# A change to a kernel

A Trainium2 kernel in raw Bass. Each change is traced through the code before it is run; then its result is given, and at the end why.

## The inputs

From the reference program:

~~~python
kernel_name = 'mk_seq_postln_d1_jaxref_r4_cb6094'
_drawn_inputs = setup_inputs
def setup_inputs(seed: int=0):
    np.random.seed(seed)
    _w = jnp.asarray
    def _L0_attn_setup():
        import jax, jax.numpy as jnp
        import numpy as np
        B, T, D = (4, 1024, 256)
        def _rmsnorm(y, w):
            return y * jax.lax.rsqrt(jnp.mean(y * y, axis=-1, keepdims=True) + 1e-06) * w
        key = jax.random.key(seed)
        ks = jax.random.split(key, 6)
        std = np.sqrt(2.0 / D).astype(np.float32)
        return {'x': jax.random.normal(ks[0], (B, T, D), dtype=jnp.float32), 'Wr': jax.random.normal(ks[1], (D, D), dtype=jnp.float32) * std, 'Wk': jax.random.normal(ks[2], (D, D), dtype=jnp.float32) * std, 'Wv': jax.random.normal(ks[3], (D, D), dtype=jnp.float32) * std, 'Wo': jax.random.normal(ks[4], (D, D), dtype=jnp.float32) * std, 'decay': jnp.ones((D,), dtype=jnp.float32) * 0.99, 'ln_w': jnp.ones((D,), dtype=jnp.float32)}
    _L0_attn_in = _L0_attn_setup()
    def _L0_ffn_setup():
        import jax, jax.numpy as jnp
        import numpy as np
        def _binarize(w):
            alpha = jax.lax.stop_gradient(jnp.mean(jnp.abs(w), axis=1, keepdims=True))
            bw = alpha * jnp.sign(w)
            return w + jax.lax.stop_gradient(bw - w)
        key = jax.random.key(seed)
        k1, k2, k3, k4, k5 = jax.random.split(key, 5)
        D, H = (256, 1024)
        x = jax.random.normal(k1, (64, 196, D), dtype=jnp.float32)
        w1 = jax.random.normal(k2, (H, D), dtype=jnp.float32) * 0.02
        b1 = jax.random.normal(k3, (H,), dtype=jnp.float32) * 0.02
        w2 = jax.random.normal(k4, (D, H), dtype=jnp.float32) * 0.02
        b2 = jax.random.normal(k5, (D,), dtype=jnp.float32) * 0.02
        return {'x': x, 'w1': w1, 'b1': b1, 'w2': w2, 'b2': b2}
    _L0_ffn_in = _L0_ffn_setup()
    _d = {'L0_attn_x': _L0_attn_in['x'], 'L0_attn_Wr': _L0_attn_in['Wr'], 'L0_attn_Wk': _L0_attn_in['Wk'], 'L0_attn_Wv': _L0_attn_in['Wv'], 'L0_attn_Wo': _L0_attn_in['Wo'], 'L0_attn_decay': _L0_attn_in['decay'], 'L0_attn_ln_w': _L0_attn_in['ln_w'], 'L0_ffn_w1': _L0_ffn_in['w1'], 'L0_ffn_b1': _L0_ffn_in['b1'], 'L0_ffn_w2': _L0_ffn_in['w2'], 'L0_ffn_b2': _L0_ffn_in['b2']}
    _x0 = _d['L0_attn_x']
    _d['L0_attn_x'] = jax.random.normal(jax.random.fold_in(jax.random.key(seed), 1), (8, 2048, 256), dtype=_x0.dtype)
    del _x0
    return _d
def setup_inputs(seed=0):
    import zlib
    import numpy as np
    out = dict(_drawn_inputs(seed))
    spreads = {'L0_attn_decay': (0.9900000095367432, 0.2), 'L0_attn_ln_w': (1.0, 0.2)}
    factors = {'L0_ffn_b1': 8.0, 'L0_ffn_b2': 2.923}
    for name, (base, spread) in spreads.items():
        noise = np.random.default_rng([zlib.crc32(name.encode()), seed]).standard_normal(out[name].shape)
        drawn = base * np.exp(spread * noise) if base else spread * noise
        out[name] = jnp.asarray(drawn.astype(out[name].dtype))
    for name, factor in factors.items():
        out[name] = (out[name] * factor).astype(out[name].dtype)
    return out
~~~

## The kernel

This version passes the check below. Parts that the changes do not touch are left out, as marked.

~~~python
import concourse.bass as bass
from concourse import mybir
from contextlib import ExitStack
P = 128
# ... lines 5 to 11 stand in the diff
    CPB = T // CH
    NCH = B * CPB
    TT = CH // P
    DC = D // P
    HC = H // P
    TOP = 16384.0
    X1S = 2048.0
    YTOP = 32768.0
    HTOP = 32768.0
    TINY_ROOT = 1e-15
    TINY = 1e-30
    EPS_RMS, EPS_LN = 1e-6, 1e-5
    CLIP_SCALE, LOG_CLIP = 1e-10, 23.025850929940457
    CLIP_DEC = 1e-7
# ... lines 26 to 28 left out
    with ctx:
        def sb(name, shape, dt=fp32):
            return ctx.enter_context(nc.sbuf_tensor(name, shape, dt))
        def sem(name):
            return ctx.enter_context(nc.semaphore(name))
        ident = sb("ident", [P, P])
        ident16 = sb("ident16", [P, P], fp16)
        ones_col = sb("ones_col", [P, 1])
        ones_sq = sb("ones_sq", [P, P])
        ones_16 = sb("ones_16", [P, P], bf16)
        proj_hi = sb("proj_hi", [P, 3, DC, D], fp16)
        proj_lo = sb("proj_lo", [P, 3, DC, D], fp16)
        wo_hi = sb("wo_hi", [P, DC, D], fp16)
        wo_lo = sb("wo_lo", [P, DC, D], fp16)
        wo_inv = sb("wo_inv", [P, 1])
        w1T = sb("w1T", [P, DC, H], fp16)
# ... lines 45 to 49 left out
        decay_f = sb("decay_f", [P, DC, CH])
        clip_g = sb("clip_g", [P, DC, T])
        w_inv = sb("w_inv", [P, 3])
        proj_in = sb("proj_in", [P, 3, DC, D])
        wo_in = sb("wo_in", [P, DC, D])
        w1_in = sb("w1_in", [P, HC, D])
        w2_in = sb("w2_in", [P, DC, H])
        w1_sgn = sb("w1_sgn", [P, HC, D], fp16)
        w2_sgn = sb("w2_sgn", [P, DC, H], fp16)
        steps = sb("steps", [P, T])
        lnw_c = sb("lnw_c", [P, DC])
# ... lines 61 to 74 stand in the diff
        r_tanh = sb("r_tanh", [P, DC, CH])
        k_sb = sb("k_sb", [P, DC, CH])
        kvg = sb("kvg", [P, DC, CH])
        state = [sb(f"state{n}", [P, DC, CH]) for n in range(2)]
        y = sb("y", [P, DC, CH])
# ... lines 80 to 86 stand in the diff
        y_sq = sb("y_sq", [P, DC, CH])
        y_sqs = sb("y_sqs", [P, CH])
        ms = sb("ms", [P, TT])
# ... lines 90 to 97 left out
        x1_hi = sb("x1_hi", [P, DC, CH], fp16)
        x1_lo = sb("x1_lo", [P, DC, CH], fp16)
# ... lines 100 to 109 left out
        warm = sb("warm", [P, 1])
# ... lines 111 to 115 left out
        ps_o = ctx.enter_context(nc.psum_tensor("ps_o", [P, 2, CH], fp32))
        ps_f = ctx.enter_context(nc.psum_tensor("ps_f", [P, 2, CH], fp32))
        ps_r = ctx.enter_context(nc.psum_tensor("ps_r", [P, 3, CH], fp32))
        ps_s = ctx.enter_context(nc.psum_tensor("ps_s", [P, CH], fp32))
        f1_bank = [ps_f[:, 0, :], ps_f[:, 1, :], ps_r[:, 2, :]]
        NF = len(f1_bank)
# ... lines 122 to 148 stand in the diff
        s_ust, s_umv, s_uve, s_urstd = sem("ust_s"), sem("umv_s"), sem("uve_s"), sem("urstd_s")
        s_x1, s_t1, s_x1h, s_x1l = sem("x1_s"), sem("t1_s"), sem("x1h_s"), sem("x1l_s")
        s_hh_odd = sem("hh_odd_s")
        s_f1, s_gelu, s_hh, s_hl = sem("f1_s"), sem("gelu_s"), sem("hh_s"), sem("hl_s")
        s_f2, s_zt, s_t2, s_zadd = sem("f2_s"), sem("zt_s"), sem("t2_s"), sem("zadd_s")
        s_zst, s_zmv, s_zve, s_zrstd, s_zout = sem("zst_s"), sem("zmv_s"), sem("zve_s"), sem("zrstd_s"), sem("zout_s")
        s_zneg, s_zshift = sem("zneg_s"), sem("zshift_s")
# ... lines 156 to 195 left out
        def _(pe):
            def transposes(dst, src, c):
                for dc in range(DC):
                    for tt in range(TT):
# ... lines 200 to 220 stand in the diff
                            pe.wait_ge(s_gelu, HC * c - 2 * HC + 6)
# ... lines 222 to 228 stand in the diff
                                n += 1
                        last.then_inc(s_proj, 1)
# ... lines 231 to 250 stand in the diff
                        for yy, w in ((y_hi, wo_hi), (y_hi, wo_lo), (y_lo, wo_hi)):
                            last = nc.tensor.matmul(dst[:, tt, :], yy[:, dc, tt * P:(tt + 1) * P], w[:, dc, :],
                                                    start=(n == 0), stop=(n == 3 * DC - 1))
                            n += 1
                last.then_inc(s_o, 1)
            def T1(c, j, first):
                pe.wait_ge(s_x1, TT * c + TT)
                if not first:
                    pe.wait_ge(s_gelu, HC * c)
                transposes(ps_f, res[j], c).then_inc(s_t1, 1)
            def F1(c, left, tiles=range(HC)):
                pe.wait_ge(s_x1h, c + 1)
                pe.wait_ge(s_x1l, c + 1)
                for hc in tiles:
                    if hc == NF - 1:
                        pe.wait_ge(s_kvg, DC * c + DC * min(left, 2))
                    if hc >= NF:
                        pe.wait_ge(s_gelu, HC * c + hc - NF + 1)
                    for dc in range(DC):
                        for n, xx in enumerate((x1_hi, x1_lo)):
                            last = nc.tensor.matmul(f1_bank[hc % NF], w1T[:, dc, hc * P:(hc + 1) * P],
                                                    xx[:, dc, :], start=(dc == 0 and n == 0),
                                                    stop=(dc == DC - 1 and n == 1))
# ... lines 274 to 289 stand in the diff
                else:
                    pe.wait_ge(s_zadd, c)
                for half in range(2):
                    for dc in range(DC):
                        for hc in range(half * HC // 2, (half + 1) * HC // 2):
                            if dc == 0:
                                pe.wait_ge(s_hl, HC * c + hc + 1)
                            for n, hh in enumerate((hid_hi, hid_lo)):
                                last = nc.tensor.matmul(ps_o[:, dc, :], w2T[:, hc, dc * P:(dc + 1) * P],
                                                        hh[:, hc, :], start=(hc == 0 and n == 0),
                                                        stop=(hc == HC - 1 and n == 1))
                        if half:
                            last.then_inc(s_f2, 1)
            def T2(c):
                pe.wait_ge(s_zt, DC * c + DC)
                for tt in range(TT):
                    for dc in range(DC):
# ... lines 307 to 339 stand in the diff
                            last = nc.tensor.transpose(bank[:, h4 * D + dc * P:h4 * D + (dc + 1) * P],
# ... lines 341 to 364 stand in the diff
                F2(i, left)
                if left > 3:
                    TX(i + 3, b + (j + 3) // CPB, (j + 3) % CPB)
# ... lines 368 to 373 stand in the diff
                if left == 3:
                    F1(i + 1, left - 1, range(3, HC // 2))
                    O(i + 2, 2, last_chunk=True)
                    F1(i + 1, left - 1, range(HC // 2, HC))
                elif left > 1:
                    F1(i + 1, left - 1, range(3 if left > 2 else 2, HC))
                if left > 3:
                    O(i + 2, 2)
# ... lines 382 to 391 stand in the diff
                for ec in ecs:
                    act.wait_ge(s_proj, 6 * c + 3 * ec + 1)
                    nc.scalar.activation(r_tanh[:, ec, :], ps_r[:, 0, :], ACT.Tanh,
                                         scale=x_scl[:, j, 2:3]).then_inc(s_r, 1)
            def ysq(c, ecs=range(DC)):
                for ec in ecs:
                    act.wait_ge(s_y, 2 * c + ec + 1)
                    nc.scalar.activation(y_sq[:, ec, :], y[:, ec, :], ACT.Square,
                                         accum_out=bounds[:, ec:ec + 1]).then_inc(s_ysq, 1)
            def yh(c):
                act.wait_ge(s_yscl, c + 1)
                nc.scalar.activation(y_hi[:, :, :], y[:, :, :], ACT.Copy, scale=y_scl[:, :]).then_inc(s_yh, 1)
            def x1h(c):
                act.wait_ge(s_t1, c + 1)
                nc.scalar.activation(x1_hi[:, :, :], ps_f[:, :, :], ACT.Copy, scale=X1S).then_inc(s_x1h, 1)
            def gelu(c, tiles=range(HC)):
                for hc in tiles:
                    act.wait_ge(s_f1, HC * c + hc + 1)
                    nc.scalar.activation(hid[:, hc, :], f1_bank[hc % NF], ACT.Gelu,
                                         bias=b1c[:, hc:hc + 1],
                                         scale=f1_scale[:, hc:hc + 1]).then_inc(s_gelu, 1)
            def zt(c):
                for dc in range(DC):
                    act.wait_ge(s_f2, DC * c + dc + 1)
                    nc.scalar.activation(z_t[:, dc, :], ps_o[:, dc, :], ACT.Identity, bias=b2c[:, dc:dc + 1],
                                         scale=alpha2[:, dc:dc + 1]).then_inc(s_zt, 1)
            def norm2(c, j):
                act.wait_ge(s_zshift, c + 1)
                for tt in range(TT):
                    nc.scalar.activation(res[j][:, tt, :], res[j][:, tt, :], ACT.Identity,
                                         bias=z_shift[:, tt:tt + 1], scale=z_rstd[:, tt:tt + 1]).then_inc(s_zout, 1)
            def hh(c, part):
# ... lines 424 to 455 stand in the diff
                for hc in range(HC):
                    nc.scalar.activation(abs_w1[:, hc, :], w1_in[:, hc, :], ACT.Abs,
                                         accum_out=alpha1[:, hc:hc + 1]).then_inc(s_alpha, 1)
            def alphas2():
                act.wait_ge(s_w2_in, 16)
                for dc in range(DC):
                    nc.scalar.activation(abs_w2[:, dc, :], w2_in[:, dc, :], ACT.Abs,
                                         accum_out=alpha2[:, dc:dc + 1]).then_inc(s_alpha, 1)
# ... lines 464 to 499 stand in the diff
                act.wait_ge(s_alpha, HC + DC + 1)
            def step(i, b, j, left):
                if left > 2:
                    r_gates(i + 2, (j + 2) % CPB)
# ... lines 504 to 518 left out
                elif left > 1:
                    if left > 2:
                        yh(i + 2)
                    for part in tile_groups(left - 1):
                        gelu(i + 1, range(part.start, part.stop))
                        if part.start % 2 == 0:
                            hh(i + 1, part)
                norm2(i, j)
# ... lines 527 to 548 stand in the diff
                                        ALU.max).then_inc(s_yq2, 1)
            def kvs(c, j, ec):
                dve.wait_ge(s_xun, c + 1)
                dve.wait_ge(s_proj, 6 * c + 3 * ec + 2)
                nc.vector.scalar_tensor_tensor(out=k_sb[:, ec, :], in0=ps_r[:, 1, :], scalar=x_scl[:, j, 3:4],
                                               in1=clip_g[:, ec, j * CH:(j + 1) * CH], op0=ALU.mult,
                                               op1=ALU.mult).then_inc(s_kg, 1)
                dve.wait_ge(s_proj, 6 * c + 3 * ec + 3)
                dve.wait_ge(s_kg, DC * c + ec + 1)
                nc.vector.scalar_tensor_tensor(out=kvg[:, ec, :], in0=ps_r[:, 2, :], scalar=x_scl[:, j, 4:5],
                                               in1=k_sb[:, ec, :], op0=ALU.mult,
                                               op1=ALU.mult).then_inc(s_kvg, 1)
            def scans(c, j, ec):
                dve.wait_ge(s_kvg, DC * c + ec + 1)
                dve.wait_ge(s_r, DC * c + ec + 1)
                first = state[(j + 1) % 2][:, ec, CH - 1:CH] if j % CPB else 0.0
                nc.vector.tensor_tensor_scan(state[j % 2][:, ec, :], decay_f[:, ec, :], kvg[:, ec, :], first,
                                             ALU.mult, ALU.add).then_inc(s_scan, 1)
                dve.wait_ge(s_scan, 2 * c + ec + 1)
                nc.vector.scalar_tensor_tensor(out=y[:, ec, :], in0=r_tanh[:, ec, :], scalar=1.0,
                                               in1=state[j % 2][:, ec, :], op0=ALU.add,
                                               op1=ALU.mult).then_inc(s_y, 1)
# ... lines 571 to 626 left out
            chain = sem("dve_setup_chain")
            done = [0]
            def link(ins):
# ... lines 630 to 649 stand in the diff
                nc.vector.scalar_tensor_tensor(out=proj_lo[:, n].rearrange("p c e -> p (c e)"), in0=proj_bank[n],
# ... lines 651 to 670 stand in the diff
                link(nc.vector.reciprocal(w_scl[:, 3:4], w_max[:, 3:4]))
                nc.vector.tensor_scalar(lnw_scl[:, :], lnw_c[:, :], w_scl[:, 3:4], None, ALU.mult).then_inc(s_lnw, 1)
# ... lines 673 to 687 stand in the diff
                                                    in1=b1c[:, :], op0=ALU.mult, op1=ALU.max))
                link(nc.vector.tensor_tensor(hid_bound[:, 1, :], hid_bound[:, 0, :], alpha1[:, :], ALU.add))
# ... lines 690 to 737 stand in the diff
                    residual1(i + 1, (j + 1) % CPB, o_tok if left > 2 else o_last)
                if left == 2:
                    for part in parts[4:]:
# ... lines 741 to 775 left out
                if left > 4:
                    xmax(i + 4, b + 1, j)
# ... lines 778 to 803 stand in the diff
            def y_unscale(c):
                nc.gpsimd.tensor_tensor(y_inv[:, 0:1], y_q[:, 1:2], half_one[:, :], ALU.pow).then_inc(s_yinv, 1)
                pool.wait_ge(s_yinv, c + 1)
                nc.gpsimd.tensor_tensor(y_inv[:, 1:2], y_inv[:, 0:1], wo_inv[:, :], ALU.mult).then_inc(s_yinv2, 1)
            def ysqs(c):
                pool.wait_ge(s_ysq, 2 * c + 2)
                nc.gpsimd.tensor_tensor(y_sqs[:, :], y_sq[:, 0, :], y_sq[:, 1, :], ALU.add).then_inc(s_ysqs, 1)
# ... lines 811 to 847 left out
            for m in (ident, ident16):
                nc.gpsimd.affine_select(out=m[:, :], in_=m[:, :], compare_op=ALU.not_equal, fill=1.0, base=0,
                                        pattern=[[-1, P]], channel_multiplier=1).then_inc(s_ident, 1)
# ... lines 851 to 881 stand in the diff
                root_rms(1)
            def step(i, b, j, left):
# ... lines 884 to 925 left out
~~~

## The check

Each version is built for the chip and then run in the instruction-level simulator with its race detector on. The run must end, and the outputs must be finite and agree with the reference within bounds. A version can fail by a data race, a semaphore race, a deadlock, NaN or inf, wrong values, a read of memory that it has not written, or a refusal by the build. The simulator fills memory that was never written with NaN and refuses most reads of bytes that still belong to an earlier tile. The race detector takes semaphore waits and drains, with what follows from them, as order. Queue order serves between TensorE's matmuls and transposes, except in the row-tile case below; on another engine it does not order a compute instruction's write after an earlier compute instruction's read, whatever the distance. It also counts as data races, when nothing orders them, two engines on one PSUM bank and 32-partition quadrant, reads included; two matmuls from different row tiles of one tiling mode into one bank and quadrant; and two Pool instructions in which different Q7 cores both read or both write the same 16 partitions, the cores being counted from each operand's start partition. A wait on an engine's compute instruction covers its earlier compute instructions. Most reads of SBUF or PSUM bytes last written under another tensor's name are refused, padding included.

## Change 1, to the kernel above

~~~diff
--- before.py
+++ after.py
@@ -5,7 +5,6 @@
 def postln_layer_kernel(nc, x, Wr, Wk, Wv, Wo, decay, ln_w, w1, b1, w2, b2, out):
     fp32, fp16, bf16 = mybir.dt.float32, mybir.dt.float16, mybir.dt.bfloat16
     ALU, ACT, AX = mybir.AluOpType, mybir.ActivationFunctionType, mybir.AxisListType
-    RMAX = bass.bass_isa.ReduceOp.max
     B, T, D = x.shape
     H = w1.shape[0]
     CH = 512
@@ -61,14 +60,12 @@
         dec_c = sb("dec_c", [P, 3, DC])
         log_clip = sb("log_clip", [P, 1])
         w_max = sb("w_max", [P, 6])
-        w_amax = sb("w_amax", [P, 6])
         w_scl = sb("w_scl", [P, 6])
         lnw_scl = sb("lnw_scl", [P, DC])
         alpha1 = sb("alpha1", [P, HC])
         alpha2 = sb("alpha2", [P, DC])
         hid_bound = sb("hid_bound", [P, 2, HC])
         x_in = [sb(f"x_in{n}", [P, TT, D]) for n in range(CPB)]
-        x_max = sb("x_max", [P, CPB, 2])
         x_scl = sb("x_scl", [P, CPB, 5])
         x_hi = sb("x_hi", [P, DC, CH], fp16)
         x_lo = sb("x_lo", [P, DC, CH], fp16)
@@ -80,7 +77,6 @@
         y_hi = sb("y_hi", [P, DC, CH], fp16)
         y_lo = sb("y_lo", [P, DC, CH], fp16)
         bounds = sb("bounds", [P, DC + 1])
-        y_norm = sb("y_norm", [P, DC])
         y_q = sb("y_q", [P, 2])
         y_scl = sb("y_scl", [P, 1])
         y_inv = sb("y_inv", [P, 2])
@@ -122,27 +118,31 @@
         proj_bank = [ps_o[:, 0, :], ps_o[:, 1, :], ps_f[:, 0, :]]
         o_tok = ps_o[:, :, :].rearrange("p a (b d) -> p (a b) d", d=D)
         o_last = ps_r[:, 0:2, :].rearrange("p a (b d) -> p (a b) d", d=D)
+        x_bank, x_split = [ps_r, ps_o], [(x_hi, x_lo), (x1_hi, x1_lo)]
         ps_bounds = ps_s[:, TT:TT + DC + 1]
         bounds_16 = bounds[:, :].bitcast(bf16)[:, 1::2]
+        ps_wmax = ps_s[:, TT + DC + 1:TT + DC + 7]
+        ps_womax = ps_f[:, 0, 0:2]
+        w_max_16 = w_max[:, :].bitcast(bf16)[:, 1::2]
         s_proj_in = [sem(f"proj_in_s{n}") for n in range(3)]
         s_wo_in, s_w1_in, s_w2_in = (sem(n) for n in ("wo_in_s", "w1_in_s", "w2_in_s"))
-        s_small_in = sem("small_in_s")
+        s_small_in, s_decay_in = sem("small_in_s"), sem("decay_in_s")
         s_zeroed, s_ident, s_const = sem("zeroed_s"), sem("ident_s"), sem("const_s")
-        s_wmax, s_wamax = sem("wmax_s"), sem("wamax_s")
+        s_wmax, s_wsum = sem("wmax_s"), sem("wsum_s")
         s_setup_pe, s_setup_ev, s_setup_v, s_setup_a = (sem(n) for n in ("setup_pe", "setup_ev", "setup_v", "setup_a"))
-        s_sgn, s_wcopy, s_ready = sem("sgn_s"), sem("wcopy_s"), sem("weights_ready_s")
-        s_winv, s_wscl, s_proj_hi, s_alpha, s_clip = sem("winv_s"), sem("wscl_s"), sem("proj_hi_s"), sem("alpha_s"), sem("clip_s")
+        s_sgn, s_sgn2, s_wcopy, s_ready = sem("sgn_s"), sem("sgn2_s"), sem("wcopy_s"), sem("weights_ready_s")
+        s_winv, s_wscl, s_proj_hi, s_alpha = sem("winv_s"), sem("wscl_s"), sem("proj_hi_s"), sem("alpha_s")
+        s_clip = sem("clip_s")
         s_lnw, s_wo_hi = sem("lnw_s"), sem("wo_hi_s")
         s_passed = [sem("passed_pool_s"), sem("passed_dve_s")]
         s_x_in = [sem(f"x_in_s{n}") for n in range(CPB)]
         s_xmax, s_xscl, s_xun = sem("xmax_s"), sem("xscl_s"), sem("xun_s")
-        s_xamax = sem("xamax_s")
         s_xtmp = sem("xtmp_s")
         s_tx, s_xh, s_xl = sem("tx_s"), sem("xh_s"), sem("xl_s")
         s_proj, s_r, s_kg, s_kvg = sem("proj_s"), sem("r_s"), sem("kg_s"), sem("kvg_s")
         s_scan, s_y, s_ysq, s_ysqs = sem("scan_s"), sem("y_s"), sem("ysq_s"), sem("ysqs_s")
-        s_ynorm, s_yq, s_yq2, s_yscl, s_yinv, s_yinv2, s_yh, s_yl = (sem(n) for n in (
-            "ynorm_s", "yq_s", "yq2_s", "yscl_s", "yinv_s", "yinv2_s", "yh_s", "yl_s"))
+        s_yq, s_yq2, s_yscl, s_yinv, s_yinv2, s_yh, s_yl = (sem(n) for n in (
+            "yq_s", "yq2_s", "yscl_s", "yinv_s", "yinv2_s", "yh_s", "yl_s"))
         s_bounds, s_xbounds = sem("bounds_s"), sem("xbounds_s")
         s_sums, s_root = sem("sums_s"), sem("root_s")
         s_o, s_ms, s_rms, s_u = sem("o_s"), sem("ms_s"), sem("rms_s"), sem("u_s")
@@ -200,21 +200,21 @@
                         last = nc.tensor.transpose(dst[:, dc, tt * P:(tt + 1) * P],
                                                    src[:, tt, dc * P:(dc + 1) * P], ident[:, :])
                 return last
-            def TX(c, b, j, first=False):
+            def TX(c, b, j, first=False, slot=0):
                 if not first:
                     pe.wait_ge(s_r, DC * c)
                     pe.wait_ge(s_kg, DC * c)
                 pe.wait_ge(s_x_in[j], 16 * b + 16)
-                transposes(ps_r, x_in[j], c).then_inc(s_tx, 1)
-            def R(c, first, looped=True, ecs=range(DC)):
+                transposes(x_bank[slot], x_in[j], c).then_inc(s_tx, 1)
+            def R(c, first, looped=True, ecs=range(DC), slot=0, ms=range(3)):
                 pe.wait_ge(s_xh, c + 1)
                 pe.wait_ge(s_xl, c + 1)
                 for ec in ecs:
-                    for m in range(3):
-                        if m == 0 and ec:
-                            pe.wait_ge(s_r, DC * c + 1)
-                        if m == 1 and ec:
-                            pe.wait_ge(s_kg, DC * c + 1)
+                    for m in ms:
+                        if m == 0 and (ec or slot):
+                            pe.wait_ge(s_r, DC * c + ec)
+                        if m == 1 and (ec or slot):
+                            pe.wait_ge(s_kg, DC * c + ec)
                         if m == 2 and (ec or not first):
                             pe.wait_ge(s_kvg, DC * c + ec)
                         if m == 2 and not ec and looped:
@@ -222,7 +222,8 @@
                         if first and not ec:
                             pe.wait_ge(s_setup_ev, m + 1)
                         n = 0
-                        for w, xx in ((proj_hi, x_hi), (proj_hi, x_lo), (proj_lo, x_hi)):
+                        for w, xx in ((proj_hi, x_split[slot][0]), (proj_hi, x_split[slot][1]),
+                                      (proj_lo, x_split[slot][0])):
                             for dc in range(DC):
                                 last = nc.tensor.matmul(ps_r[:, m, :], w[:, m, dc, ec * P:(ec + 1) * P],
                                                         xx[:, dc, :], start=(n == 0), stop=(n == 3 * DC - 1))
@@ -231,20 +232,16 @@
             def O(c, k, last_chunk=False):
                 dst = o_last if last_chunk else o_tok
                 pe.wait_ge(s_ysqs, c + 1)
-                if k:
-                    pe.wait_ge(s_ms, c)
                 for tt in range(TT):
                     last = nc.tensor.matmul(ps_s[:, tt:tt + 1], y_sqs[:, tt * P:(tt + 1) * P], ones_col[:, :],
                                             start=True, stop=True)
                 last.then_inc(s_sums, 1)
                 pe.wait_ge(s_yh, c + 1)
                 pe.wait_ge(s_yl, c + 1)
-                if k == 0:
-                    pe.wait_ge(s_wcopy, 2)
                 if k >= 2 and not last_chunk:
                     pe.wait_ge(s_zadd, c - 1)
                 elif k == 1:
-                    pe.wait_ge(s_u, TT)
+                    pe.wait_ge(s_wcopy, 4)
                 for tt in range(TT):
                     n = 0
                     for dc in range(DC):
@@ -274,16 +271,18 @@
                     last.then_inc(s_f1, 1)
             def sum_xbound(c):
                 pe.wait_ge(s_xmax, c + 1)
-                pe.wait_ge(s_ms, c - 1)
                 nc.tensor.matmul(ps_bounds[:, DC:DC + 1], ones_16[:, :], bounds_16[:, DC:DC + 1], start=True,
                                  stop=True).then_inc(s_xbounds, 1)
             def sum_bounds(c, left):
                 pe.wait_ge(s_ysq, 2 * c + 2)
-                pe.wait_ge(s_ms, c)
                 if left > 3:
                     pe.wait_ge(s_xtmp, c + 2)
                 nc.tensor.matmul(ps_bounds[:, 0:DC], ones_16[:, :], bounds_16[:, 0:DC], start=True,
                                  stop=True).then_inc(s_bounds, 1)
+            def sum_wmax(dst, m, n, maxima):
+                pe.wait_ge(s_wmax, maxima)
+                nc.tensor.matmul(dst, ones_16[:, :], w_max_16[:, m:m + n], start=True,
+                                 stop=True).then_inc(s_wsum, 1)
             def F2(c, left):
                 if left > 2:
                     pe.wait_ge(s_u, TT * c + 2 * TT)
@@ -307,33 +306,34 @@
                         last = nc.tensor.transpose(o_tok[:, tt, dc * P:(dc + 1) * P],
                                                    z_t[:, dc, tt * P:(tt + 1) * P], ident[:, :])
                 last.then_inc(s_t2, 1)
-            pe.wait_ge(s_ident, 2)
-            TX(0, 0, 0, True)
-            for n in range(3):
+            def proj_transposes(n):
                 pe.wait_ge(s_proj_in[n], 16)
                 for dc in range(DC):
                     for ec in range(DC):
                         last = nc.tensor.transpose(proj_bank[n][:, dc * D + ec * P:dc * D + (ec + 1) * P],
                                                    proj_in[:, n, ec, dc * P:(dc + 1) * P], ident[:, :])
                 last.then_inc(s_setup_pe, 1)
-            def other_weights():
+            def wo_transposes():
                 pe.wait_ge(s_wo_in, 16)
                 for dc in range(DC):
                     for ec in range(DC):
-                        last = nc.tensor.transpose(ps_s[:, dc * D + ec * P:dc * D + (ec + 1) * P],
+                        last = nc.tensor.transpose(ps_f[:, 1, dc * D + ec * P:dc * D + (ec + 1) * P],
                                                    wo_in[:, ec, dc * P:(dc + 1) * P], ident[:, :])
                 last.then_inc(s_setup_pe, 1)
+            def w1_transposes():
                 pe.wait_ge(s_sgn, 1)
-                for dc in range(DC):
-                    bank = ps_o[:, dc, :].bitcast(fp16)
+                pe.wait_ge(s_setup_v, 2)
+                for dc in range(DC):
+                    bank = ps_f[:, dc, :].bitcast(fp16)
                     for hc in range(HC):
                         last = nc.tensor.transpose(bank[:, hc * P:(hc + 1) * P],
                                                    w1_sgn[:, hc, dc * P:(dc + 1) * P], ident16[:, :])
                 last.then_inc(s_setup_pe, 1)
             def w2_transposes():
-                pe.wait_ge(s_sgn, 2)
+                pe.wait_ge(s_sgn2, 1)
+                pe.wait_ge(s_u, TT)
                 for half in range(2):
-                    bank = ps_f[:, half, :].bitcast(fp16)
+                    bank = ps_o[:, half, :].bitcast(fp16)
                     for h4 in range(HC // 2):
                         for dc in range(DC):
                             hc = half * (HC // 2) + h4
@@ -341,24 +341,52 @@
                                                        w2_sgn[:, dc, hc * P:(hc + 1) * P], ident16[:, :])
                 last.then_inc(s_setup_pe, 1)
             def prologue():
-                R(0, True, looped=False)
-                TX(1, 0, 1)
-                other_weights()
-                R(1, False, looped=False, ecs=(0,))
+                pe.wait_ge(s_ident, 2)
+                TX(0, 0, 0, True)
+                sum_xbound(0)
+                for n in range(3):
+                    proj_transposes(n)
+                    if n:
+                        pe.wait_ge(s_wscl, n)
+                    else:
+                        pe.wait_ge(s_xtmp, 1)
+                    sum_wmax(ps_wmax[:, n:n + 1], n, 1, n + 1)
+                for n in range(3 * TT):
+                    nc.tensor.transpose(ps_f[:, 1, 0:P], ident[:, :], ident[:, :])
+                R(0, True, looped=False, ecs=(0,), ms=range(2))
+                pe.wait_ge(s_wscl, 3)
+                sum_xbound(1)
+                R(0, True, looped=False, ecs=(0,), ms=(2,))
+                pe.wait_ge(s_setup_ev, 3)
+                wo_transposes()
+                sum_wmax(ps_womax, 3, 2, 5)
+                TX(1, 0, 1, True, slot=1)
+                R(0, True, looped=False, ecs=(1,))
+                R(1, False, looped=False, ecs=(0,), slot=1)
+                pe.wait_ge(s_xtmp, 2)
+                sum_bounds(0, 0)
                 pe.wait_ge(s_setup_v, 2)
                 O(0, 0)
+                pe.wait_ge(s_ms, 1)
+                sum_xbound(2)
+                w1_transposes()
+                R(1, False, looped=False, ecs=(1,), slot=1)
+                TX(2, 0, 2)
+                pe.wait_ge(s_wcopy, 2)
+                T1(0, 0, True)
+                pe.wait_ge(s_xtmp, 3)
+                sum_wmax(ps_wmax[:, 5:6], 5, 1, 6)
+                F1(0, NCH, range(NF))
+                pe.wait_ge(s_ready, 2)
+                sum_bounds(1, 0)
+                F1(0, NCH, range(NF, HC))
                 w2_transposes()
-                R(1, False, looped=False, ecs=(1,))
-                TX(2, 0, 2)
-                pe.wait_ge(s_wcopy, 4)
-                T1(0, 0, True)
-                F1(0, NCH, range(NF))
-                F1(0, NCH, range(NF, HC))
                 O(1, 1)
             def step(i, b, j, left):
                 if left > 2:
                     R(i + 2, False)
                 if left > 3:
+                    pe.wait_ge(s_ms, i + 2)
                     sum_xbound(i + 3)
                 if left > 1:
                     T1(i + 1, (j + 1) % CPB, False)
@@ -368,6 +396,7 @@
                 if left > 1:
                     F1(i + 1, left - 1, range(0, 2))
                 if left > 2:
+                    pe.wait_ge(s_ms, i + 2)
                     sum_bounds(i + 2, left)
                     F1(i + 1, left - 1, range(2, 3))
                 T2(i)
@@ -382,10 +411,10 @@
             steps_of(pe, prologue, step)
         @block.scalar
         def _(act):
-            def xh(c, j):
+            def xh(c, j, slot=0):
                 act.wait_ge(s_tx, c + 1)
                 act.wait_ge(s_xscl, c + 1)
-                nc.scalar.activation(x_hi[:, :, :], ps_r[:, 0:DC, :], ACT.Copy,
+                nc.scalar.activation(x_split[slot][0][:, :, :], x_bank[slot][:, 0:DC, :], ACT.Copy,
                                      scale=x_scl[:, j, 0:1]).then_inc(s_xh, 1)
             def r_gates(c, j, ecs=range(DC)):
                 act.wait_ge(s_xun, c + 1)
@@ -424,32 +453,34 @@
                 act.wait_ge(s_gelu, HC * c + part.stop)
                 nc.scalar.activation(hid_hi[:, part, :], hid[:, part, :], ACT.Copy,
                                      scale=hid_scale[:, :]).then_inc(s_hh, part.stop - part.start)
+            act.dma_start(dec_c[:, 0, :], decay.rearrange("(c p) -> p c", p=P),
+                          allow_slow_non_contiguous=True).then_inc(s_decay_in, 16)
             act.dma_start(lnw_c[:, :], ln_w.rearrange("(c p) -> p c", p=P),
-                          allow_slow_non_contiguous=True).then_inc(s_small_in, 16)
-            act.dma_start(dec_c[:, 0, :], decay.rearrange("(c p) -> p c", p=P),
                           allow_slow_non_contiguous=True).then_inc(s_small_in, 16)
             act.dma_start(b1c[:, :], b1.rearrange("(c p) -> p c", p=P),
                           allow_slow_non_contiguous=True).then_inc(s_small_in, 16)
             act.dma_start(b2c[:, :], b2.rearrange("(c p) -> p c", p=P),
                           allow_slow_non_contiguous=True).then_inc(s_small_in, 16)
-            act.wait_ge(s_small_in, 64)
+            act.wait_ge(s_decay_in, 16)
             nc.scalar.activation(dec_c[:, 1, :], dec_c[:, 0, :], ACT.Sigmoid).then_inc(s_setup_a, 1)
-            xh(0, 0)
             act.wait_ge(s_setup_v, 1)
             nc.scalar.activation(dec_c[:, 2, :], dec_c[:, 1, :], ACT.Ln).then_inc(s_setup_a, 1)
+            xh(0, 0)
             for n in range(3):
                 act.wait_ge(s_setup_pe, n + 1)
-                act.wait_ge(s_wscl, 1)
+                act.wait_ge(s_wscl, n + 1)
                 nc.scalar.activation(proj_hi[:, n].rearrange("p c e -> p (c e)"), proj_bank[n], ACT.Copy,
                                      scale=w_scl[:, n:n + 1]).then_inc(s_proj_hi, 1)
-            def clip_table(dc):
-                nc.scalar.activation(clip_g[:, dc, :], steps[:, :], ACT.Exp, bias=log_clip[:, :],
-                                     scale=dec_c[:, 2, dc:dc + 1]).then_inc(s_setup_a, 1)
+            def clip_table(n):
+                cols = slice(n * CH, (n + 1) * CH)
+                for dc in range(DC):
+                    nc.scalar.activation(clip_g[:, dc, cols], steps[:, cols], ACT.Exp, bias=log_clip[:, :],
+                                         scale=dec_c[:, 2, dc:dc + 1]).then_inc(s_setup_a, 1)
             def wo_split_hi():
                 act.wait_ge(s_setup_pe, 4)
                 act.wait_ge(s_lnw, 1)
                 for dc in range(DC):
-                    nc.scalar.activation(wo_hi[:, dc, :], ps_s[:, dc * D:(dc + 1) * D], ACT.Copy,
+                    nc.scalar.activation(wo_hi[:, dc, :], ps_f[:, 1, dc * D:(dc + 1) * D], ACT.Copy,
                                          scale=lnw_scl[:, dc:dc + 1]).then_inc(s_wo_hi, 1)
             def alphas1():
                 act.wait_ge(s_w1_in, 16)
@@ -464,36 +495,39 @@
             def w1_copies():
                 act.wait_ge(s_setup_pe, 5)
                 for dc in range(DC):
-                    nc.scalar.activation(w1T[:, dc, :], ps_o[:, dc, :].bitcast(fp16), ACT.Copy).then_inc(s_wcopy, 1)
+                    nc.scalar.activation(w1T[:, dc, :], ps_f[:, dc, :].bitcast(fp16), ACT.Copy).then_inc(s_wcopy, 1)
             def w2_copies():
                 act.wait_ge(s_setup_pe, 6)
                 for half in range(2):
                     dst = w2T[:, half * 4:half * 4 + 4, :].rearrange("p a d -> p (a d)")
-                    nc.scalar.activation(dst, ps_f[:, half, :].bitcast(fp16), ACT.Copy).then_inc(s_wcopy, 1)
+                    nc.scalar.activation(dst, ps_o[:, half, :].bitcast(fp16), ACT.Copy).then_inc(s_wcopy, 1)
             def prologue():
                 act.wait_ge(s_setup_a, 2)
                 act.wait_ge(s_const, 1)
-                for dc in range(DC):
-                    clip_table(dc)
-                r_gates(0, 0)
-                xh(1, 1)
+                clip_table(0)
+                r_gates(0, 0, (0,))
                 wo_split_hi()
+                xh(1, 1, slot=1)
+                clip_table(1)
+                r_gates(0, 0, (1,))
                 ysq(0)
+                alphas1()
+                r_gates(1, 1, (0,))
+                yh(0)
+                alphas2()
+                clip_table(2)
+                clip_table(3)
                 w1_copies()
-                yh(0)
-                r_gates(1, 1, (0,))
-                alphas1()
-                alphas2()
+                r_gates(1, 1, (1,))
+                xh(2, 2)
+                x1h(0)
+                ysq(1)
+                nc.scalar.activation(warm[:, :], ones_col[:, :], ACT.Gelu)
+                act.wait_ge(s_ready, 1)
+                gelu(0, range(NF))
+                yh(1)
+                gelu(0, range(NF, HC))
                 w2_copies()
-                r_gates(1, 1, (1,))
-                x1h(0)
-                nc.scalar.activation(warm[:, :], ones_col[:, :], ACT.Gelu)
-                xh(2, 2)
-                ysq(1)
-                act.wait_ge(s_ready, 1)
-                gelu(0, range(4))
-                yh(1)
-                gelu(0, range(4, HC))
                 act.wait_ge(s_ready, 2)
                 for part in tile_groups(NCH):
                     hh(0, part)
@@ -527,22 +561,21 @@
             steps_of(act, prologue, step)
         @block.vector
         def _(dve):
-            def xmax(c, b, j, setup=False):
+            def xmax(c, b, j):
                 dve.wait_ge(s_x_in[j], 16 * b + 16)
-                dst = x_max[:, j, 0:1] if setup else bounds[:, DC:DC + 1]
-                nc.vector.tensor_reduce(dst, x_in[j][:, :, :], AX.XY, ALU.max,
+                nc.vector.tensor_reduce(bounds[:, DC:DC + 1], x_in[j][:, :, :], AX.XY, ALU.max,
                                         apply_absolute_value=True).then_inc(s_xmax, 1)
-            def xl(c, j):
+            def xl(c, j, slot=0):
                 dve.wait_ge(s_xh, c + 1)
-                nc.vector.scalar_tensor_tensor(out=x_lo[:, :, :], in0=ps_r[:, 0:DC, :], scalar=x_scl[:, j, 0:1],
-                                               in1=x_hi[:, :, :], op0=ALU.mult,
+                nc.vector.scalar_tensor_tensor(out=x_split[slot][1][:, :, :], in0=x_bank[slot][:, 0:DC, :],
+                                               scalar=x_scl[:, j, 0:1], in1=x_split[slot][0][:, :, :], op0=ALU.mult,
                                                op1=ALU.subtract).then_inc(s_xl, 1)
             def take_xbound(c, j):
-                dve.wait_ge(s_xbounds, c - 2)
+                dve.wait_ge(s_xbounds, c + 1)
                 nc.vector.tensor_scalar(x_scl[:, j, 1:2], ps_bounds[:, DC:DC + 1], TINY, 1.0 / TOP, ALU.max,
                                         ALU.mult).then_inc(s_xtmp, 1)
             def take_bounds(c):
-                dve.wait_ge(s_bounds, c - 1)
+                dve.wait_ge(s_bounds, c + 1)
                 nc.vector.tensor_reduce(y_q[:, 0:1], ps_bounds[:, 0:DC], AX.X, ALU.add).then_inc(s_yq, 1)
                 dve.wait_ge(s_yq, c + 1)
                 nc.vector.tensor_scalar(y_q[:, 1:2], y_q[:, 0:1], 1.0 / YTOP ** 2, TINY, ALU.mult,
@@ -630,20 +663,22 @@
                 done[0] += 1
                 ins.then_inc(chain, 1)
                 dve.wait_ge(chain, done[0])
-            xmax(0, 0, 0, setup=True)
+            def proj_scale(n):
+                nc.vector.tensor_reduce(w_max[:, n:n + 1], proj_in[:, n], AX.XY, ALU.max,
+                                        apply_absolute_value=True).then_inc(s_wmax, 1)
+                dve.wait_ge(s_wsum, n + 1)
+                link(nc.vector.tensor_scalar(w_inv[:, n:n + 1], ps_wmax[:, n:n + 1], TINY, 1.0 / TOP, ALU.max, ALU.mult))
+                nc.vector.reciprocal(w_scl[:, n:n + 1], w_inv[:, n:n + 1]).then_inc(s_wscl, 1)
+            xmax(0, 0, 0)
+            dve.wait_ge(s_decay_in, 16)
+            dve.wait_ge(s_setup_a, 1)
+            nc.vector.tensor_scalar_max(dec_c[:, 1, :], dec_c[:, 1, :], CLIP_DEC).then_inc(s_setup_v, 1)
+            take_xbound(0, 0)
             for n in range(3):
                 dve.wait_ge(s_proj_in[n], 16)
-                nc.vector.tensor_reduce(w_max[:, n:n + 1], proj_in[:, n], AX.XY, ALU.max,
-                                        apply_absolute_value=True).then_inc(s_wmax, 1)
-            dve.wait_ge(s_setup_a, 1)
-            dve.wait_ge(s_small_in, 64)
-            nc.vector.tensor_scalar_max(dec_c[:, 1, :], dec_c[:, 1, :], CLIP_DEC).then_inc(s_setup_v, 1)
-            dve.wait_ge(s_wamax, 1)
-            link(nc.vector.tensor_scalar_max(w_max[:, 0:3], w_amax[:, 0:3], TINY))
-            link(nc.vector.reciprocal(w_scl[:, 0:3], w_max[:, 0:3]))
-            nc.vector.tensor_scalar_mul(w_scl[:, 0:3], w_scl[:, 0:3], TOP).then_inc(s_wscl, 1)
-            nc.vector.tensor_scalar_mul(w_inv[:, 0:1], w_max[:, 0:1], 0.5 / TOP)
-            nc.vector.tensor_scalar_mul(w_inv[:, 1:3], w_max[:, 1:3], 1.0 / TOP).then_inc(s_winv, 1)
+                proj_scale(n)
+            dve.wait_ge(s_wscl, 1)
+            nc.vector.tensor_scalar_mul(w_inv[:, 0:1], w_inv[:, 0:1], 0.5).then_inc(s_winv, 1)
             xl(0, 0)
             for n in range(3):
                 dve.wait_ge(s_proj_hi, n + 1)
@@ -651,20 +686,16 @@
                                                scalar=w_scl[:, n:n + 1],
                                                in1=proj_hi[:, n].rearrange("p c e -> p (c e)"), op0=ALU.mult,
                                                op1=ALU.subtract).then_inc(s_setup_ev, 1)
-            def decay_rows():
-                dve.wait_ge(s_const, 1)
-                for dc in range(DC):
-                    nc.vector.tensor_scalar(decay_f[:, dc, :], steps[:, 0:CH], 0.0, dec_c[:, 1, dc:dc + 1],
-                                            ALU.mult, ALU.add)
             def wo_maxima():
                 dve.wait_ge(s_wo_in, 16)
+                dve.wait_ge(s_small_in, 48)
                 nc.vector.tensor_reduce(w_max[:, 3:4], wo_in[:, :, :], AX.XY, ALU.max,
                                         apply_absolute_value=True).then_inc(s_wmax, 1)
                 nc.vector.tensor_reduce(w_max[:, 4:5], lnw_c[:, :], AX.X, ALU.max,
                                         apply_absolute_value=True).then_inc(s_wmax, 1)
             def wo_scale():
-                dve.wait_ge(s_wamax, 2)
-                link(nc.vector.tensor_scalar_max(w_max[:, 3:5], w_amax[:, 3:5], TINY_ROOT))
+                dve.wait_ge(s_wsum, 4)
+                link(nc.vector.tensor_scalar_max(w_max[:, 3:5], ps_womax, TINY_ROOT))
                 link(nc.vector.tensor_scalar(w_max[:, 3:4], w_max[:, 3:4], w_max[:, 4:5], 1.0 / TOP, ALU.mult,
                                              ALU.mult))
                 nc.vector.tensor_copy(wo_inv[:, :], w_max[:, 3:4])
@@ -673,15 +704,15 @@
             def wo_split_lo():
                 dve.wait_ge(s_wo_hi, DC)
                 for dc in range(DC):
-                    last = nc.vector.scalar_tensor_tensor(out=wo_lo[:, dc, :], in0=ps_s[:, dc * D:(dc + 1) * D],
+                    last = nc.vector.scalar_tensor_tensor(out=wo_lo[:, dc, :], in0=ps_f[:, 1, dc * D:(dc + 1) * D],
                                                           scalar=lnw_scl[:, dc:dc + 1], in1=wo_hi[:, dc, :],
                                                           op0=ALU.mult, op1=ALU.subtract)
                 last.then_inc(s_setup_v, 1)
-            def sign(src, dst, landed):
+            def sign(src, dst, landed, done_s):
                 dve.wait_ge(landed, 16)
                 link(nc.vector.tensor_scalar(dst[:, :, :], src[:, :, :], 0.0, None, ALU.is_lt))
                 nc.vector.scalar_tensor_tensor(out=dst[:, :, :], in0=src[:, :, :], scalar=0.0, in1=dst[:, :, :],
-                                               op0=ALU.is_gt, op1=ALU.subtract).then_inc(s_sgn, 1)
+                                               op0=ALU.is_gt, op1=ALU.subtract).then_inc(done_s, 1)
             def hidden_bound():
                 dve.wait_ge(s_alpha, HC + DC)
                 link(nc.vector.scalar_tensor_tensor(out=hid_bound[:, 0, :], in0=b1c[:, :], scalar=-1.0,
@@ -690,48 +721,48 @@
                 nc.vector.tensor_reduce(w_max[:, 5:6], hid_bound[:, 1, :], AX.X, ALU.max).then_inc(s_wmax, 1)
                 nc.vector.tensor_scalar_mul(f1_scale[:, :], alpha1[:, :], 1.0 / (D * X1S)).then_inc(s_ready, 1)
             def hidden_scale():
-                dve.wait_ge(s_wamax, 3)
-                link(nc.vector.tensor_scalar_max(w_max[:, 5:6], w_amax[:, 5:6], TINY))
+                dve.wait_ge(s_wsum, 5)
+                link(nc.vector.tensor_scalar_max(w_max[:, 5:6], ps_wmax[:, 5:6], TINY))
                 link(nc.vector.reciprocal(w_scl[:, 5:6], w_max[:, 5:6]))
                 nc.vector.tensor_scalar_mul(hid_scale[:, :], w_scl[:, 5:6], HTOP).then_inc(s_ready, 1)
                 nc.vector.tensor_scalar(alpha2[:, :], alpha2[:, :], w_max[:, 5:6], 1.0 / (H * HTOP), ALU.mult,
                                         ALU.mult).then_inc(s_alpha, 1)
-            def clip_min():
-                for dc in range(DC):
-                    dve.wait_ge(s_setup_a, 3 + dc)
-                    nc.vector.tensor_scalar_min(clip_g[:, dc, :], clip_g[:, dc, :], 1.0).then_inc(s_clip, 1)
+            def prologue():
+                xmax(1, 0, 1)
+                wo_maxima()
+                take_xbound(1, 1)
                 dve.wait_ge(s_clip, DC)
-            def prologue():
-                decay_rows()
-                clip_min()
-                xmax(1, 0, 1, setup=True)
-                wo_maxima()
                 kvs(0, 0, 0)
-                sign(w1_in, w1_sgn, s_w1_in)
-                kvs(0, 0, 1)
                 wo_scale()
                 scans(0, 0, 0)
+                xl(1, 1, slot=1)
+                kvs(0, 0, 1)
                 scans(0, 0, 1)
-                xl(1, 1)
                 wo_split_lo()
-                sign(w2_in, w2_sgn, s_w2_in)
+                xmax(2, 0, 2)
+                take_bounds(0)
+                dve.wait_ge(s_clip, 2 * DC)
+                kvs(1, 1, 0)
                 yl(0)
-                kvs(1, 1, 0)
+                sign(w1_in, w1_sgn, s_w1_in, s_sgn)
                 mean_sq(0)
-                xmax(2, 0, 2, setup=True)
+                scans(1, 1, 0)
+                take_xbound(2, 2)
                 residual1(0, 0)
                 ustats(0)
                 hidden_bound()
                 kvs(1, 1, 1)
                 norm1(0, 0, 0)
-                scans(1, 1, 0)
+                scans(1, 1, 1)
                 x1l(0)
+                xl(2, 2)
                 hidden_scale()
-                scans(1, 1, 1)
-                xl(2, 2)
-                xmax(3, 0, 3)
+                take_bounds(1)
+                sign(w2_in, w2_sgn, s_w2_in, s_sgn2)
                 yl(1)
                 mean_sq(1)
+                xmax(3, 0, 3)
+                dve.wait_ge(s_clip, 4 * DC)
             def step(i, b, j, left):
                 parts = tile_groups(left)
                 if left > 1:
@@ -778,26 +809,12 @@
             steps_of(dve, prologue, step)
         @block.gpsimd
         def _(pool):
-            def x_bound(c, j):
-                pool.wait_ge(s_xmax, c + 1)
-                nc.gpsimd.partition_all_reduce(x_max[:, j, 1:2], x_max[:, j, 0:1], P, RMAX).then_inc(s_xamax, 1)
-                pool.wait_ge(s_xamax, c + 1)
-                nc.gpsimd.tensor_scalar(x_scl[:, j, 1:2], x_max[:, j, 1:2], TINY, 1.0 / TOP, ALU.max,
-                                        ALU.mult).then_inc(s_xtmp, 1)
             def scales(c, j):
                 pool.wait_ge(s_xtmp, c + 1)
                 nc.gpsimd.tensor_tensor(x_scl[:, j, 0:1], x_scl[:, j, 1:2], neg_one[:, :], ALU.pow).then_inc(s_xscl, 1)
             def unscales(c, j):
                 nc.gpsimd.tensor_tensor(x_scl[:, j, 2:5], w_inv[:, :],
                                         x_scl[:, j, 1:2].to_broadcast([P, 3]), ALU.mult).then_inc(s_xun, 1)
-            def y_bound(c):
-                pool.wait_ge(s_ysq, 2 * c + 2)
-                nc.gpsimd.partition_all_reduce(y_norm[:, :], bounds[:, 0:DC], P, RMAX).then_inc(s_ynorm, 1)
-                pool.wait_ge(s_ynorm, c + 1)
-                nc.gpsimd.tensor_tensor(y_q[:, 0:1], y_norm[:, 0:1], y_norm[:, 1:2], ALU.add).then_inc(s_yq, 1)
-                pool.wait_ge(s_yq, c + 1)
-                nc.gpsimd.tensor_scalar(y_q[:, 1:2], y_q[:, 0:1], 1.0 / YTOP ** 2, TINY, ALU.mult,
-                                        ALU.max).then_inc(s_yq2, 1)
             def y_scale(c):
                 pool.wait_ge(s_yq2, c + 1)
                 nc.gpsimd.tensor_tensor(y_scl[:, :], y_q[:, 1:2], neg_half[:, 0:1], ALU.pow).then_inc(s_yscl, 1)
@@ -851,31 +868,33 @@
             nc.gpsimd.memset(log_clip[:, :], LOG_CLIP)
             nc.gpsimd.iota(steps[:, :], [[1, T]], base=0, channel_multiplier=0,
                            allow_small_or_imprecise_dtypes=True).then_inc(s_const, 1)
-            x_bound(0, 0)
+            pool.wait_ge(s_const, 1)
+            pool.wait_ge(s_setup_v, 1)
+            for dc in range(DC):
+                nc.gpsimd.tensor_scalar(decay_f[:, dc, :], steps[:, 0:CH], 0.0, dec_c[:, 1, dc:dc + 1],
+                                        ALU.mult, ALU.add)
             scales(0, 0)
-            pool.wait_ge(s_wmax, 3)
-            nc.gpsimd.partition_all_reduce(w_amax[:, 0:3], w_max[:, 0:3], P, RMAX).then_inc(s_wamax, 1)
+            pool.wait_ge(s_winv, 1)
+            unscales(0, 0)
+            def clip_min(n):
+                for dc in range(DC):
+                    pool.wait_ge(s_setup_a, 3 + DC * n + dc)
+                    nc.gpsimd.tensor_scalar(clip_g[:, dc, n * CH:(n + 1) * CH], clip_g[:, dc, n * CH:(n + 1) * CH],
+                                            1.0, 1.0, ALU.min, ALU.mult).then_inc(s_clip, 1)
             def prologue():
-                pool.wait_ge(s_winv, 1)
-                unscales(0, 0)
-                x_bound(1, 1)
+                clip_min(0)
                 scales(1, 1)
                 unscales(1, 1)
-                pool.wait_ge(s_wmax, 5)
-                nc.gpsimd.partition_all_reduce(w_amax[:, 3:5], w_max[:, 3:5], P, RMAX).then_inc(s_wamax, 1)
-                pool.wait_ge(s_lnw, 1)
-                y_bound(0)
+                clip_min(1)
                 y_scale(0)
                 y_unscale(0)
                 ysqs(0)
                 root_rms(0)
-                x_bound(2, 2)
+                clip_min(2)
+                clip_min(3)
                 scales(2, 2)
                 unscales(2, 2)
                 root_u(0)
-                pool.wait_ge(s_wmax, 6)
-                nc.gpsimd.partition_all_reduce(w_amax[:, 5:6], w_max[:, 5:6], P, RMAX).then_inc(s_wamax, 1)
-                y_bound(1)
                 y_scale(1)
                 y_unscale(1)
                 ysqs(1)
~~~

### Trace

**1. Inventory.**
- Declarations: `RMAX`, `w_amax`, `x_max` and `y_norm` go. `x_bank`, `x_split`, `ps_wmax` (`ps_s` columns 7:13), `ps_womax` (`ps_f` bank 0) and `w_max_16` arrive. Semaphores `s_decay_in`, `s_wsum`, `s_sgn2` replace `s_wamax`, `s_xamax`, `s_ynorm`.
- PE: `TX`/`R` gain `slot` and `ms`. `O`, `sum_xbound` and `sum_bounds` lose their `s_ms` waits. `sum_wmax` is new. Wo transposes move to `ps_f` bank 1, w1 to `ps_f`, w2 to `ps_o`. The prologue is reordered, and `step` gains two `s_ms` waits.
- ACT: decay has its own semaphore, clip tables go by 512 columns, copies follow the new banks.
- DVE: matmul sums replace the Pool reductions, bound waits become `c + 1`, the prologue is reordered.
- Pool: takes `decay_f` and `clip_min`; all reductions leave.

**2. `ps_s` during weight setup.** PE writes and DVE reads this bank, so every alternation needs order. `sum_xbound(0)` is read by `take_xbound(0, 0)`, and PE waits `s_xtmp` 1 before the first `sum_wmax`. The next two wait `s_wscl` 1 and 2, incremented after DVE's linked PSUM read. `s_wscl` 3 precedes `sum_xbound(1)`, and `s_xtmp` 2 precedes `sum_bounds(0, 0)`. DVE waits `s_wsum` n+1. This alternates strictly.

**3. `O` without `s_ms`.** Can its sums hit `ps_s` while `take_bounds(0)` reads? `O` waits `s_ysqs` 1. Pool issues `ysqs(0)` after `y_scale(0)`, which waits `s_yq2` 1, after that read. `pe.wait_ge(s_ms, 1)` then protects `sum_xbound(2)`. Before `sum_wmax(ps_wmax[:, 5:6], 5, 1, 6)` stands `s_xtmp` 3; before `sum_bounds(1, 0)` stands `s_ready` 2, after `hidden_scale` read `ps_wmax`. `O(1, 1)` gets `s_ysqs` 2 behind `y_scale(1)`. In the loop `s_ms` i+2 equals the removed counts, c-1 for c=i+3 and c for c=i+2. The last-chunk `O` runs at left=3, after the left>2 wait. Closed.

**4. Counts.** `s_wsum`: three projections, Wo/ln gives 4, hidden gives 5; DVE waits 1, 2, 3, 4, 5. `s_wmax`: 3, then 5, then 6. `s_xbounds` reaches 3 in the prologue and chunk 3 needs 4, so `c + 1` fits. `s_bounds` reaches 2 and chunk 2 needs 3. `s_setup_a` is 2 before the clips, then 3+2n+dc. `s_clip` ends at 8 = 4*DC. `s_setup_pe`: 3, Wo 4, w1 5, w2 6. `s_small_in` now totals 48, waited in full.

**5. `ps_f`.** Filler transposes write bank 1 while ACT may read bank 0 (`proj_bank[2]`): different banks. `wo_transposes` follows on PE. `ps_womax` enters bank 0 after `s_setup_ev` 3, past both projection readers. `w1_transposes` waits `s_setup_v` 2, from `wo_split_lo`, which follows `wo_scale` and waits `s_wo_hi` DC. `T1(0, 0, True)` waits `s_wcopy` 2. F1 tiles 0 and 1 wait for `x1h` and `x1l`; tile 2 waits `s_kvg` 4.

**6. `ps_o`.** `TX(1, ..., slot=1)` overwrites proj banks 0 and 1 after `s_setup_ev` 3. `O(0, 0)` follows `R(1, slot=1)`, which waited `s_xh` 2 and `s_xl` 2. `w2_transposes` waits `s_u` TT, so residual reads are past. `O(1, 1)` waits `s_wcopy` 4. One 1024-element fp16 row is 2048 bytes, one bank.

**7. `ps_r` and borrowed x1 buffers.** R(0) ec=1 waits `s_r`, `s_kg`, `s_kvg` 1; R(1) ec=0 waits 2 of each because `slot` is true; ec=1 waits 3. `TX(2, 0, 2)` waits 4 and 4. `x1h(0)` overwrites `x1_hi` only after `s_t1`, later than every R(1) matmul on PE; `x1l(0)` follows `x1h`. `xh(2, 2)` waits `s_tx` 3, after R(0). Step 0's R(2) needs `s_gelu` 6, already reached or reachable.

**8. Does the new order deadlock?** DVE's `take_xbound(1, 1)` needs PE past R(0) m=0,1, which needs only `xl(0, 0)` and `s_setup_ev` 2. PE's five maxima precede that wait on DVE. `wo_scale` releases `s_lnw`; ACT splits Wo, then does `xh(1)`; DVE then does `xl(1)` and `kvs(0, 0, 1)`. PE's R(0) ec=1 needs only first-half gates. `scans(0, 0, 1)` feeds ysq and `sum_bounds(0)`. `yl(0)` and `sign` precede `mean_sq(0)`, whose sums are issued before O waits on yh. `take_xbound(2)` follows. R(1) ec=1 feeds `kvs(1, 1, 1)`; `norm1`, T1, x1h and x1l follow. `hidden_scale` reaches ready 2 after PE's fifth wsum, which precedes F1. ACT `gelu(0, range(NF))` needs three F1 tiles, issued before PE's ready-2 wait. `yh(1)` needs `sum_bounds(1)`, which ready 2 frees. w2 copies follow gelu 8 while PE's transposes wait only `s_sgn2` and `s_u`. No cycle.

**9. Same-engine hazards.** `yl(0)` reads `y` and `scans(1, 1, 0)` writes it on DVE. The `link` wait inside `sign` lies between and covers `yl(0)`. `w_inv[:, 0:1]` is rewritten after `s_wscl` 1, so its reciprocal has read it. `proj_lo`'s read of `w_scl` is ordered through ACT's `s_wscl` wait. `kvg` reuse follows `s_scan`. `bounds[:, DC]` is rewritten only after the matching `take_xbound`. ACT's `ysq(1)` rewrites `bounds` after `yh(0)`, hence after `take_bounds(0)`, and `y_sq` after `s_t1`, hence after `ysqs(0)`.

**10. Pool.** `decay_f` reads `steps` after `s_const` and `dec_c` after `s_setup_v` 1. Its writes carry no increment, but `unscales(0, 0)` later increments `s_xun`, which `kvs` waits before any scan. `clip_min` uses SBUF only, in place, on finished columns. DVE waits 2, 4 and 8 before chunks 0, 1 and 2 onward. No Pool operand is in PSUM.

**11. Arithmetic.** A sum of 128 nonnegative maxima replaces the maximum. Bf16 truncation loses under one percent, and fp16 has headroom above 16384 and 32768. The Wo scale shrinks most: sums near 35 and 140 leave values near 0.3, and the fp16 hi/lo pair still resolves near 1e-7 relative. `wo_inv`, `w_inv` and `alpha2` use the same sums, so scales cancel.

**12. Left-out lines.** The fill of `ones_16` is unprinted, and its first PE read is now much earlier, after `s_ident` 2. A Pool memset ahead of the `affine_select` calls would be covered. For the `y_q` reuse by `take_bounds(1)`: Pool's `root_rms(0)` follows `y_unscale(0)`, so a wait on it would cover.

**13. Weighing.** No printed fault was found. The riskiest access is the shared `ps_s` bank in `O` without `s_ms`, closed by `pool.wait_ge(s_yq2, c + 1)` before `ysqs` and by `pe.wait_ge(s_ms, i + 2)`. The forecast is a pass, with leftover risk in the hidden `ones_16` fill and helper waits.

Verdict before the run: it passes the check (chance of passing: 83 in 100).

### Result

The version passed the check. It also gave the right result on a Trainium2 chip.

## Why change 1 passed

A near version failed with a data race:

~~~text
PsumBankConflict: PSUM bank conflict (core 0): PE WRITE(ps_r) and the earlier Activation READ(ps_r) both use PSUM bank 4, partitions 0-31, and nothing orders them: the earlier instruction is Activation instruction #19 and engine PE is only synchronized with Activation instructions through #16.
Prior Instruction I-2066 : ACT Activation wait:S[proj_s]>=4 out=[dt.float32@r_tanh_set+512:[[1024, 128], [1, 512]]] in=[dt.float32@ps_r_set:[[1536, 128], [1, 512]], 0, dt.float32@x_scl_set+2:[[20, 128], [1, 1]], 0] func=ActivationFunctionType.Tanh  update:S[r_s]++1
[cut]
~~~

From that version to this one:

~~~diff
--- before.py
+++ after.py
@@ -212,8 +212,8 @@
                 for ec in ecs:
                     for m in ms:
-                        if m == 0 and ec:
-                            pe.wait_ge(s_r, DC * c + 1)
-                        if m == 1 and ec:
-                            pe.wait_ge(s_kg, DC * c + 1)
+                        if m == 0 and (ec or slot):
+                            pe.wait_ge(s_r, DC * c + ec)
+                        if m == 1 and (ec or slot):
+                            pe.wait_ge(s_kg, DC * c + ec)
                         if m == 2 and (ec or not first):
                             pe.wait_ge(s_kvg, DC * c + ec)
@@ -758,6 +758,6 @@
                 xl(2, 2)
                 hidden_scale()
+                take_bounds(1)
                 sign(w2_in, w2_sgn, s_w2_in, s_sgn2)
-                take_bounds(1)
                 yl(1)
                 mean_sq(1)
~~~

The easiest place to break is `ps_r` bank 0 at the start of `R(1, False, looped=False, ecs=(0,), slot=1)`. In the kernel before the change, `TX(1, 0, 1)` wrote `ps_r` itself and waited `s_r` and `s_kg` at `DC * c`, so the later R matmuls were covered. Now `TX(1, 0, 1, True, slot=1)` writes `ps_o` and skips both waits. What keeps the bank safe is `if m == 0 and (ec or slot): pe.wait_ge(s_r, DC * c + ec)`, which gives 2 for c=1, ec=0. The matching `s_kg` wait, also 2, guards bank 1.

The near version had `if m == 0 and ec`, so ec=0 had no `s_r` wait. Its message names a PE write and an Activation Tanh read of `ps_r` waiting `proj_s>=4`, that is `6 * c + 3 * ec + 1` with c=0, ec=1: `r_gates(0, 0, (1,))`. PE was synchronized only through Activation #16 and the read was #19. The message does not print the PE instruction; it is likely the first matmul of R(1).

The deciding rule comes from the check and the PSUM page: two engines on one bank and quadrant need an order, reads included. The moved `take_bounds(1)` does not bear on this pair; moving it alone was not run.

The trace in hindsight. The forecast was right. Step 7 decided it, with the waits of 2 before R(1) ec=0.

Step 7 is false in "waits 2 of each because `slot` is true": that holds for `s_r` and `s_kg`; the `s_kvg` wait of 2 comes from `(ec or not first)`.

Step 8 is false in "PE's five maxima precede that wait on DVE": the five `s_wmax` increments are DVE reductions, and only three `sum_wmax` matmuls precede `sum_xbound(1)` on PE.

Step 12 rested on left-out lines for the `ones_16` fill. The pass settles it for the simulator. The chip's right result agrees but proves no ordering.

To carry over. When a change moves a producer to another PSUM bank and drops its waits, check whether later matmuls into the old bank relied on them, and recount each wait for the first trip with ec=0.
